# A change to a kernel

A Trainium2 kernel in Tile for eight cores. Each change is traced through the code before it is run; then its result is given, and at the end why.

## The inputs

From the reference program:

~~~python
kernel_name = 'mk_flamingo_gated_d1_seqx_r8_4a287d'
~~~

The reference program's inputs, by name, type and shape, before any split over the cores:

~~~text
x: bfloat16 [8, 128, 256]
ctx_2048: bfloat16 [8, 128, 256]
g_xattn: bfloat16 [1]
g_ffn: bfloat16 [1]
L0_xattn_ssm_kernel: bfloat16 [16, 256]
L0_xattn_D: bfloat16 [16]
L0_ffn_gating_w: bfloat16 [256, 8]
L0_ffn_w1: bfloat16 [8, 256, 1024]
L0_ffn_b1: bfloat16 [8, 1024]
L0_ffn_w2: bfloat16 [8, 1024, 256]
L0_ffn_b2: bfloat16 [8, 256]
~~~

## The kernel

This version passes the check below.

~~~python
import numpy as np
import ml_dtypes
from concourse import mybir
import concourse.bass as bass
BF = mybir.dt.bfloat16
F16 = mybir.dt.float16
F32 = mybir.dt.float32
U32 = mybir.dt.uint32
ALU = mybir.AluOpType
ACT = mybir.ActivationFunctionType
ALL = ("core_a", "core_b", "hbm")
CAP = 320
NT = 384
def input_shard_spec():
    return {
        "x": (None, ALL, None),
        "ctx_2048": (None, ALL, None),
        "L0_xattn_ssm_kernel": (ALL, None),
        "L0_xattn_D": (ALL,),
        "L0_ffn_w1": (ALL, None, None),
        "L0_ffn_b1": (ALL, None),
        "L0_ffn_w2": (ALL, None, None),
        "L0_ffn_b2": (ALL, None),
    }
def _consts():
    p = np.arange(128)
    return -(p[:, None] >= p[None, :]).astype(np.float32).astype(ml_dtypes.bfloat16)
def _consts16():
    iota = np.broadcast_to(np.arange(NT, dtype=np.float32), (128, NT))
    eye = np.eye(128, dtype=np.float32)
    return np.concatenate([eye, iota], axis=1).astype(np.float16)
def _consts32():
    p = np.arange(128, dtype=np.float32)
    last = np.where(p < CAP - 256, p + 257, 5000.0).astype(np.float32)
    cols = [p + 1, p + 129, last] + [np.full(128, i, np.float32) for i in range(8)]
    return np.stack(cols, axis=1).astype(np.float32)
def kernel(tc, ins, outs):
    with tc.manual_schedule():
        _body(tc, ins, outs)
def _body(tc, ins, outs):
    nc = tc.nc
    x, ctx = ins["x"], ins["ctx_2048"]
    kern, Dp = ins["L0_xattn_ssm_kernel"], ins["L0_xattn_D"]
    gw, w1, b1, w2, b2 = (ins["L0_ffn_" + k] for k in ("gating_w", "w1", "b1", "w2", "b2"))
    g1, g2 = ins["g_xattn"], ins["g_ffn"]
    out = outs[0]
    G = [list(range(8))]
    V, S, P, PE, SP = nc.vector, nc.scalar, nc.gpsimd, nc.tensor, nc.sync
    cbf = nc.inline_tensor(_consts(), name="cbf")
    c16 = nc.inline_tensor(_consts16(), name="c16")
    c32 = nc.inline_tensor(_consts32(), name="c32")
    with tc.sbuf_pool(name="sb", bufs=1) as sb, tc.psum_pool(name="ps", bufs=1) as ps:
        def st(shape, dt, name):
            return sb.tile(shape, dt, name=name)
        def pw(shape, dt, name):
            return ps.tile(shape, dt, name=name, tag="w", bufs=4)
        ring = [0]
        def pz(shape, dt, name):
            tags = ["x20", "x21", "lg", "dum", "w", "w", "w", "w"]
            t = tags[ring[0] % 8]
            ring[0] += 1
            return pw(shape, dt, name) if t == "w" else ps.tile(shape, dt, name=name, tag=t)
        xs, cs = st([128, 256], BF, "xs"), st([128, 256], BF, "cs")
        ds = st([128, 2], BF, "ds")
        DI = st([128, 2, 128], BF, "DI")
        gs = st([128, 2], BF, "gs")
        K = st([128, 128], BF, "K")
        K16 = st([128, 128 + NT], F16, "K16")
        K32 = st([128, 11], F32, "K32")
        Wg = st([128, 2, 8], F16, "Wg")
        T = st([128, 768], BF, "T")
        kp = st([1, 2, 384], BF, "kp")
        gt = st([128, 2, 8], BF, "gt")
        W1 = st([128, 2, 1024], BF, "W1")
        W1c = st([128, 2, 1024], BF, "W1c")
        cmb = st([128, 1024], BF, "cmb")
        TD = st([128, 2, 128], BF, "TD")
        W2 = st([128, 8, 256], BF, "W2")
        b1r = st([8, 128], BF, "b1r")
        b2b = st([128, 256], BF, "b2b")
        ones = st([128, 128], BF, "ones")
        I = st([128, 128], BF, "I")
        eps = st([128, 1], F32, "eps")
        mean1 = st([128, 128], BF, "mean1")
        hT = st([128, 8, CAP], BF, "hT")
        dum = ps.tile([128, 512], F32, name="dum", tag="dum")
        x2 = [ps.tile([128, 128], F32, name=f"x2{k}", tag=f"x2{k}") for k in range(2)]
        lg = ps.tile([128, 8], F32, name="lg", tag="lg")
        wm = st([128, 512], BF, "wm")
        def warm(n, cols=512):
            for _ in range(n):
                PE.matmul(dum[:, 0:cols], wm[:, 0:128], wm[:, 0:cols], start=True, stop=True)
        V.memset(wm[:], 0.0)
        V.memset(kp[:, :, 0:128], 0.0)
        V.memset(ones[:], 1.0)
        SP.dma_start(out=kp[0:1, :, 128:384], in_=kern[:, :].rearrange("(o h) l -> o h l", o=1))
        SP.dma_start(out=xs[:], in_=x[:, :, :].rearrange("b c l -> c b l"))
        SP.dma_start(out=cs[:], in_=ctx[:, :, :].rearrange("b c l -> c b l"))
        kps = kp[0:1, :, :]
        src = bass.AP(tensor=kps.tensor, offset=kps.offset + 128, ap=[list(kps.ap[0]), [-1, 128], [1, 640]])
        SP.dma_start(out=T[:, 0:640], in_=src)
        SP.dma_start(out=K32[:], in_=c32[:, :])
        SP.dma_start(out=K[:], in_=cbf[:, :])
        SP.dma_start(out=W1[:], in_=w1[0, :, :].rearrange("(k p) h -> p k h", p=128))
        SP.dma_start(out=K16[:], in_=c16[:, :])
        SP.dma_start(out=W2[:], in_=w2[0, :, :].rearrange("(k p) d -> p k d", p=128))
        SP.dma_start(out=b1r[:], in_=b1[0, :].rearrange("(k p) -> k p", p=128))
        SP.dma_start(out=b2b[:], in_=b2[0:1, :].broadcast_to([128, 256]))
        S.preload_act_table_set("natural_log_exp_and_others")
        P.dma_start(out=gs[:, 0:1], in_=g1[:].rearrange("(o h) -> o h", o=1).broadcast_to([128, 1]))
        P.dma_start(out=ds[:], in_=Dp[:].rearrange("(o h) -> o h", o=1).broadcast_to([128, 2]))
        P.affine_select(I[:], ones[:], pattern=[[-1, 128]], compare_op=ALU.is_equal, fill=0.0, base=0, channel_multiplier=1)
        P.dma_start(out=gt[:], in_=gw[:, :].rearrange("(k p) e -> p k e", p=128))
        P.dma_start(out=gs[:, 1:2], in_=g2[:].rearrange("(o h) -> o h", o=1).broadcast_to([128, 1]))
        V.memset(eps[:], 1e-5)
        V.memset(mean1[:], -1.0 / 256.0)
        gf = st([128, 2], F32, "gf")
        tg = st([128, 2], F32, "tg")
        def gate_a(k):
            c = slice(k, k + 1)
            V.tensor_scalar(gf[:, c], gs[:, c], 30.0, 2.0, ALU.min, ALU.mult)
            S.activation(gf[:, c], gf[:, c], ACT.Exp)
        def gate_b(k):
            c = slice(k, k + 1)
            V.tensor_scalar(gf[:, c], gf[:, c], 1.0, None, ALU.add)
            V.reciprocal(gf[:, c], gf[:, c])
            V.tensor_scalar(tg[:, c], gf[:, c], -2.0, 1.0, ALU.mult, ALU.add)
        bst = st([128, 6], F32, "bst")
        mv = st([128, 2], F32, "mv")
        rs = st([128, 1], F32, "rs")
        q = st([128, 256], BF, "q")
        cT = st([128, 2, 128], BF, "cT")
        xT = st([128, 2, 128], BF, "xT")
        qT = st([128, 2, 128], BF, "qT")
        def transposes(src_t):
            pt = pw([128, 2, 128], BF, "pt")
            for k in range(2):
                PE.transpose(pt[:, k, :], src_t[:, k * 128 : (k + 1) * 128], I[:])
            return pt
        warm(7)
        V.bn_stats(bst[:], xs[:])
        gate_a(0)
        V.bn_aggr(mv[:], bst[:])
        S.activation(rs[:], mv[:, 1:2], ACT.Ln, bias=eps[:])
        S.activation(rs[:], rs[:], ACT.Exp, scale=-0.5)
        gate_b(0)
        P.tensor_tensor(
            DI[:], I[:].unsqueeze(1).broadcast_to([128, 2, 128]), ds[:].unsqueeze(2).broadcast_to([128, 2, 128]), ALU.mult
        )
        ptc = transposes(cs)
        S.copy(cT[:], ptc[:])
        kv = [[st([128, 8, 8, 8], BF, f"kv{m}{h}") for h in range(2)] for m in range(2)]
        cTv = cT[:].rearrange("p m (h i b) -> p m h i b", h=2, b=8)
        def mkkv(m, h, eng):
            a = cTv[:, m, h].unsqueeze(2).broadcast_to([128, 8, 8, 8])
            bq = cTv[:, m, h].unsqueeze(1).broadcast_to([128, 8, 8, 8])
            eng.tensor_tensor(kv[m][h][:], a, bq, ALU.mult)
        TA = T[:].rearrange("p (h w) -> p h w", h=2)[:, :, 0:128]
        V.tensor_tensor(rs[:], rs[:], tg[:, 0:1], ALU.mult)
        mkkv(0, 0, V)
        V.tensor_scalar(q[:], xs[:], mv[:, 0:1], rs[:], ALU.subtract, ALU.mult)
        mkkv(1, 1, P)
        mkkv(0, 1, V)
        V.tensor_tensor(TD[:], TA, DI[:], ALU.add)
        mkkv(1, 0, V)
        V.tensor_scalar(gf[:, 1:2], gs[:, 1:2], 30.0, 2.0, ALU.min, ALU.mult)
        cm = pw([128, 8], F32, "cm")
        PE.matmul(cm[:], mean1[:], gt[:, 0, :], start=True, stop=False)
        PE.matmul(cm[:], mean1[:], gt[:, 1, :], start=False, stop=True)
        ptx = transposes(xs)
        ncs = st([128, 8], F32, "ncs")
        S.copy(ncs[:], cm[:])
        S.copy(xT[:], ptx[:])
        P.tensor_tensor(Wg[:], gt[:], ncs[:].unsqueeze(1).broadcast_to([128, 2, 8]), ALU.add)
        qTv = qT[:].rearrange("p m (h i b) -> p m h i b", h=2, b=8)
        Pm = [st([128, 8, 2, 8, 8], BF, f"Pm{l}") for l in range(2)]
        ysb = [[st([128, 8, 8, 8], BF, f"ysb{l}{h}") for h in range(2)] for l in range(2)]
        def kvf(m, h):
            return kv[m][h][:].rearrange("p i j b -> p (i j b)")
        def conv(l, h, part=(0, 1), y=None):
            if y is None:
                y = pw([128, 8, 8, 8], F32, "y")
            yf = y[:].rearrange("p i j b -> p (i j b)")
            steps = (
                [(DI[:, h, :], kvf(0, h)), (TA[:, h, :], kvf(0, h))]
                if l == 0
                else [(T[:, 384 * h + 128 : 384 * h + 256], kvf(0, h)), (TD[:, h, :], kvf(1, h))]
            )
            for k in part:
                PE.matmul(yf, steps[k][0], steps[k][1], start=(k == 0), stop=(k == 1))
            return y
        def qmul(l, h, y, act):
            src = y
            if act:
                S.copy(ysb[l][h][:], y[:])
                src = ysb[l][h]
            qq = qTv[:, l, h].unsqueeze(2).broadcast_to([128, 8, 8, 8])
            V.tensor_tensor(Pm[l][:, :, h], src[:], qq, ALU.mult)
        y00 = conv(0, 0, (0,))
        ptq = transposes(q)
        S.copy(qT[:], ptq[:])
        conv(0, 0, (1,), y00)
        y01 = conv(0, 1)
        y10 = conv(1, 0)
        y11 = conv(1, 1)
        S.copy(ysb[0][0][:], y00[:])
        S.activation(gf[:, 1:2], gf[:, 1:2], ACT.Exp)
        qmul(0, 1, y01, False)
        qq = qTv[:, 0, 0].unsqueeze(2).broadcast_to([128, 8, 8, 8])
        V.tensor_tensor(Pm[0][:, :, 0], ysb[0][0][:], qq, ALU.mult)
        xb = st([128, 256], BF, "xb")
        def lhs(l, i):
            return Pm[l][:, i].rearrange("p h j b -> p (h j b)")
        def project(l):
            for i in range(8):
                PE.matmul(x2[l][:], lhs(l, i), I[:], start=False, stop=(i == 7))
            for i in range(8):
                PE.matmul(lg[:], lhs(l, i), Wg[:, l, :], start=False, stop=(l == 1 and i == 7))
        for l in range(2):
            PE.matmul(x2[l][:], xT[:, l, :], I[:], start=True, stop=False)
            PE.matmul(lg[:], xT[:, l, :], Wg[:, l, :], start=(l == 0), stop=False)
        qmul(1, 0, y10, True)
        project(0)
        S.copy(ysb[1][1][:], y11[:])
        S.copy(xb[:, 0:128], x2[0][:])
        V.tensor_tensor(Pm[1][:, :, 1], ysb[1][1][:], qTv[:, 1, 1].unsqueeze(2).broadcast_to([128, 8, 8, 8]), ALU.mult)
        project(1)
        cw = []
        for k in range(2):
            c = pw([128, 512], F32, "cw")
            for j in range(2):
                PE.matmul(c[:], mean1[:], W1[:, j, k * 512 : k * 512 + 512], start=(j == 0), stop=(j == 1))
            cw.append(c)
        warm(1)
        bst2 = st([128, 2, 6], F32, "bst2")
        mv2 = st([128, 2], F32, "mv2")
        rs2 = st([128, 1], F32, "rs2")
        mx = st([128, 8], F32, "mx")
        ix = st([128, 8], U32, "ix")
        eq = st([128, 8, 2], BF, "eq")
        mk = st([128, 8], F32, "mk")
        nr = st([128, 8, 1], F32, "nr")
        io8 = K32[:, 3:11]
        oe = st([128, 3, 256], BF, "oe")
        P.memset(oe[64:128, 2, :], 0.0)
        gate_b(1)
        V.bn_stats(bst2[:, 0, :], xb[:, 0:128])
        V.max(mx[:], lg[:])
        S.copy(xb[:, 128:256], x2[1][:])
        V.bn_stats(bst2[:, 1, :], xb[:, 128:256])
        V.max_index(ix[:], mx[:], lg[:])
        V.bn_aggr(mv2[:], bst2[:])
        V.tensor_tensor(
            eq[:],
            io8.unsqueeze(2).broadcast_to([128, 8, 2]),
            ix[:, 0:2].unsqueeze(1).broadcast_to([128, 8, 2]),
            ALU.is_equal,
        )
        V.tensor_tensor(mk[:], eq[:, :, 0], eq[:, :, 1], ALU.add)
        S.activation(rs2[:], mv2[:, 1:2], ACT.Ln, bias=eps[:])
        S.activation(rs2[:], rs2[:], ACT.Exp, scale=-0.5)
        S.copy(cmb[:, 0:512], cw[0][:])
        S.copy(cmb[:, 512:1024], cw[1][:])
        def center(c, eng):
            cc_ = slice(256 * c, 256 * c + 256)
            eng.tensor_tensor(W1c[:, :, cc_], W1[:, :, cc_], cmb[:, cc_].unsqueeze(1).broadcast_to([128, 2, 256]), ALU.add)
        nb = st([128, 1], F32, "nb")
        E = st([128, 8], F32, "E")
        Sm = st([128, 1], F32, "Sm")
        E2 = st([128, 8], F32, "E2")
        den = st([128, 1], F32, "den")
        wt = st([128, 8, 1], F32, "wt")
        def weights():
            yield V.tensor_tensor(E2[:], E[:], mk[:], ALU.mult)
            yield V.reduce_sum(den[:], E2[:], axis=mybir.AxisListType.X)
            yield V.scalar_tensor_tensor(den[:], Sm[:], 1e-8, den[:], ALU.mult, ALU.add)
            yield V.reciprocal(den[:], den[:])
            yield V.tensor_scalar(wt[:, :, 0], E2[:], den[:], tg[:, 1:2], ALU.mult, ALU.mult)
        mr = st([128, 8, 2], BF, "mr")
        xr = st([128, 8, 256], BF, "xr")
        nrr = st([128, 8, 1], F32, "nrr")
        wr = st([128, 8, 1], F32, "wr")
        PIECES = [(4, 4), (2, 2), (0, 2)]
        NP = len(PIECES)
        sd = [st([128, 8, 32 * n], BF, f"sd{k}") for k, (_, n) in enumerate(PIECES)]
        rv = [st([128, 8, 32 * n], BF, f"rv{k}") for k, (_, n) in enumerate(PIECES)]
        fa = [st([128, n, 256], BF, f"fa{k}") for k, (_, n) in enumerate(PIECES)]
        fo = [st([128, 32 * n], BF, f"fo{k}") for k, (_, n) in enumerate(PIECES)]
        xo = [st([128, 32 * n], BF, f"xo{k}") for k, (_, n) in enumerate(PIECES)]
        outs_all = [mr[:], xr[:], nrr[:], wr[:]] + [t[:] for t in rv + fa]
        with tc.collective(replica_groups=G, shared_outs=outs_all, sems=5 + 2 * NP) as cc:
            a2a, ag = "R p S f -> S p R f", "R p f -> S p R f"
            tok = "R (c b) S f -> S (R c) b f"
            def send(k, dst, src, **kw):
                return cc.remote_dma_broadcast_einops(dst[:], src[:], remote_sem=cc.sems[k], **kw)
            def sendf(k, dst, src, **kw):
                d = dst[:].rearrange("p b l -> p (b l)").rearrange("p (s f) -> p s f", s=8)
                return cc.remote_dma_broadcast_einops(d, src[:], remote_sem=cc.sems[k], **kw)
            def recv(k, dst, n):
                cc.wait_inc(cc.sems[k], n, acquire=[dst[:]])
            xrv = xr[:].rearrange("p b (h f) -> p h b f", h=2)
            def sendx(h):
                return cc.remote_dma_broadcast_einops(
                    xrv[:, h], xb[:, h * 128 : h * 128 + 128], remote_sem=cc.sems[1 + 3 * h], repeat="R (c b) f -> S (R c) b f", sizes={"b": 8}
                )
            n1 = sendx(0)
            n4 = sendx(1)
            n0 = send(0, mr, eq, rearrange=tok, sizes={"b": 8})
            recv(0, mr, n0)
            I16, IO = K16[:, 0:128], K16[:, 128 : 128 + NT]
            incb = st([128, 8], BF, "incb")
            pe16 = st([128, 8], F16, "pe16")
            pos = st([128, 8], F32, "pos")
            ms = st([128, 8], F32, "ms")
            b1T = st([128, 8], F32, "b1T")
            posB = st([128, 1024], F16, "posB")
            pp = pw([128, 8], F32, "pp")
            V.tensor_tensor_scan(incb[:], mr[:, :, 0], mr[:, :, 1], 0.0, ALU.add, ALU.add)
            for k in range(2):
                PE.matmul(pp[:], K[:], mr[:, :, k], start=(k == 0), stop=False)
            PE.matmul(pp[:], ones[:], incb[:], start=False, stop=True)
            V.tensor_tensor(ms[:], mr[:, :, 0], mr[:, :, 1], ALU.add)
            V.tensor_scalar(nr[:, :, 0], mk[:], rs2[:], None, ALU.mult)
            V.tensor_copy(pos[:], pp[:])
            V.scalar_tensor_tensor(pe16[:], pos[:], 1.0, ms[:], ALU.add, ALU.mult)
            V.tensor_scalar(nb[:], mx[:, 0:1], rs2[:], -1.0, ALU.mult, ALU.mult)
            n2 = send(2, nrr, nr, rearrange=tok, sizes={"b": 8})
            b1p = pw([128, 8], BF, "b1p")
            PE.transpose(b1p[:], b1r[:], I[0:8, 0:8])
            V.tensor_copy(b1T[:], b1p[:])
            center(0, V)
            for c in (1, 2, 3):
                center(c, P)
            for hh in range(2):
                pr = pw([128, 512], F32, "pr")
                for r in range(4):
                    rr = hh * 4 + r
                    PE.matmul(pr[:, r * 128 : (r + 1) * 128], pe16[:, rr : rr + 1].broadcast_to([128, 128]), I16, start=True, stop=True)
                if hh == 0:
                    S.activation(E[:], lg[:], ACT.Exp, bias=nb[:], scale=rs2[:], accum_out=Sm[:])
                S.copy(posB[:, hh * 512 : hh * 512 + 512], pr[:])
            warm(2)
            for h, n in enumerate((n1, n4)):
                cc.wait_inc(cc.sems[1 + 3 * h], n, acquire=[xrv[:, h]])
            recv(2, nrr, n2)
            wid = [min(CAP, 128 * b + 128) for b in range(8)]
            Dt = [st([128, wid[b]], BF, f"D{b}") for b in range(8)]
            pb = [pw([128, CAP], F32, f"pb{k}") for k in range(2)]
            wsteps = weights()
            order = [7, 6, 5, 4, 3, 2, 0, 1]
            for j, b in enumerate(order):
                V.tensor_scalar(Dt[b][:], IO[:, 0 : wid[b]], pos[:, b : b + 1], nrr[:, b, :], ALU.is_equal, ALU.mult)
            def disp(j, k):
                b = order[j]
                PE.matmul(
                    pb[k][:, 0 : wid[b]], xr[:, b, k * 128 : (k + 1) * 128], Dt[b][:], start=(j == 0), stop=(j == 7)
                )
            for j in range(6):
                for k in range(2):
                    disp(j, k)
            for k in range(2):
                disp(6, k)
                disp(7, k)
            bT = st([128, 2, CAP], BF, "bT")
            V.tensor_copy(bT[:, 0, :], pb[0][:])
            S.copy(bT[:, 1, :], pb[1][:])
            pid = P.partition_id()
            xrf = xr[:].rearrange("p b l -> p (b l)")
            for k, (b0, n) in enumerate(PIECES):
                P.tensor_copy(xo[k][:], xrf[:, bass.ds(pid * (32 * n) + b0 * 256, 32 * n)])
            CT = st([128, 3, 1024], BF, "CT")
            b2T = st([128, 2], F32, "b2T")
            b2p = pz([128, 2], F32, "b2p")
            for k in range(2):
                PE.matmul(b2p[:, k : k + 1], b2b[0:1, k * 128 : k * 128 + 128], ones[0:1, 0:1], start=True, stop=True)
            S.copy(b2T[:], b2p[:])
            hps = {}
            def ffn1(m, k):
                if m not in hps:
                    hps[m] = pz([128, CAP], F32, "hp")
                PE.matmul(hps[m][:], W1c[:, k, m * 128 : (m + 1) * 128], bT[:, k, :], start=(k == 0), stop=(k == 1))
            def relu(m):
                if m % 2 == 0:
                    S.activation(hT[:, m, :], hps[m][:], ACT.Relu, bias=b1T[:, m : m + 1])
                else:
                    V.tensor_scalar(hT[:, m, :], hps[m][:], b1T[:, m : m + 1], 0.0, ALU.add, ALU.max)
            ffn1(0, 0)
            ffn1(1, 0)
            ffn1(0, 1)
            relu(0)
            ffn1(1, 1)
            relu(1)
            next(wsteps, None)
            next(wsteps, None)
            for m in range(2, 8):
                ffn1(m, 0)
                ffn1(m, 1)
                relu(m)
                if m % 2:
                    next(wsteps, None)
            n3 = send(3, wr, wt, rearrange=tok, sizes={"b": 8})
            recv(3, wr, n3)
            for k in (0, 2, 1):
                V.tensor_scalar(CT[:, k, 128 * k :], posB[:, 128 * k :], K32[:, k : k + 1], None, ALU.is_equal)
            def ffn2(s):
                op = pz([128, 256], F32, "op")
                for m in range(8):
                    PE.matmul(op[:], hT[:, m, s * 128 : (s + 1) * 128], W2[:, m, :], start=(m == 0), stop=(m == 7))
                V.tensor_tensor(oe[:, s, :], op[:], b2b[:], ALU.add)
            ffn2(0)
            oT = st([128, 2, 64], BF, "oT")
            for d in range(2):
                opT = pz([128, 64], F32, "opT")
                for m in range(8):
                    PE.matmul(opT[:], W2[:, m, d * 128 : d * 128 + 128], hT[:, m, 256:320], start=(m == 0), stop=(m == 7))
                S.activation(oT[:, d, :], opT[:], ACT.Identity, bias=b2T[:, d : d + 1])
            ffn2(1)
            oq = pz([64, 2, 128], BF, "oq")
            for d in range(2):
                PE.transpose(oq[:, d, :], oT[:, d, :], I[:])
            S.copy(oe[0:64, 2, :], oq[:].rearrange("p d f -> p (d f)"))
            cps = {}
            def comb(b, ss):
                use = [s for s in (0, 2, 1) if s <= b]
                if b not in cps:
                    cps[b] = pz([128, 256], F32, "cp")
                for s in ss:
                    if s in use:
                        PE.matmul(
                            cps[b][:], CT[:, s, b * 128 : (b + 1) * 128], oe[:, s, :], start=(s == use[0]), stop=(s == use[-1])
                        )
            def scale(b):
                k = [i for i, (b0, n) in enumerate(PIECES) if b0 <= b < b0 + n][0]
                j = (b - PIECES[k][0]) * 256
                o = sd[k][:].rearrange("p s f -> p (s f)")[:, j : j + 256]
                if b % 2 == 0:
                    S.mul(o, cps[b][:], wr[:, b, :])
                else:
                    V.tensor_scalar(o, cps[b][:], wr[:, b, :], None, ALU.mult)
            def total(k):
                fp = pz([128, 32 * PIECES[k][1]], F32, "fp")
                for r in range(8):
                    PE.matmul(fp[:], I[:], rv[k][:, r, :], start=(r == 0), stop=(r == 7))
                V.tensor_tensor(fo[k][:], fp[:], xo[k][:], ALU.add)
            def out_piece(k):
                total(k)
                n = sendf(5 + NP + k, fa[k], fo[k], repeat=ag)
                recv(5 + NP + k, fa[k], n)
            def give(k):
                n = send(5 + k, rv[k], sd[k], rearrange=a2a)
                recv(5 + k, rv[k], n)
            for b in (7, 6, 5, 4):
                comb(b, [0, 2])
            for b in (7, 6, 5, 4):
                comb(b, [1])
                scale(b)
            give(0)
            for b in (3, 2):
                comb(b, [0, 2, 1])
                scale(b)
            give(1)
            for b in (1, 0):
                comb(b, [0, 2, 1])
                scale(b)
            give(2)
            for k in range(NP):
                out_piece(k)
            for k, (b0, n) in enumerate(PIECES):
                (S, SP, SP)[k].dma_start(out=out[b0 : b0 + n, :, :].rearrange("b p l -> p b l"), in_=fa[k][:])
~~~

## The check

Each version is built for the chip and then run in the instruction-level simulator with its race detector on. The run must end, and the outputs must be finite and agree with the reference within bounds. A version can fail by a data race, a semaphore race, a deadlock, NaN or inf, wrong values, a read of memory that it has not written, or a refusal by the build. The simulator fills memory that was never written with NaN and refuses most reads of bytes that still belong to an earlier tile. Tile gives a tile its slot at its first write; tiles of one tag take their slots in the order in which the code first writes them, while other ready work may be reordered; a deadlock over slots is found when the kernel is built.

## Change 1, to the kernel above

~~~diff
--- before.py
+++ after.py
@@ -2,6 +2,7 @@
 import ml_dtypes
 from concourse import mybir
 import concourse.bass as bass
+from concourse.replica_groups import get_cc_xor_peer_info
 BF = mybir.dt.bfloat16
 F16 = mybir.dt.float16
 F32 = mybir.dt.float32
@@ -280,12 +281,11 @@
         xr = st([128, 8, 256], BF, "xr")
         nrr = st([128, 8, 1], F32, "nrr")
         wr = st([128, 8, 1], F32, "wr")
-        PIECES = [(4, 4), (2, 2), (0, 2)]
+        PIECES = [(6, 2), (4, 2), (2, 2), (0, 2)]
         NP = len(PIECES)
         sd = [st([128, 8, 32 * n], BF, f"sd{k}") for k, (_, n) in enumerate(PIECES)]
         rv = [st([128, 8, 32 * n], BF, f"rv{k}") for k, (_, n) in enumerate(PIECES)]
         fa = [st([128, n, 256], BF, f"fa{k}") for k, (_, n) in enumerate(PIECES)]
-        fo = [st([128, 32 * n], BF, f"fo{k}") for k, (_, n) in enumerate(PIECES)]
         xo = [st([128, 32 * n], BF, f"xo{k}") for k, (_, n) in enumerate(PIECES)]
         outs_all = [mr[:], xr[:], nrr[:], wr[:]] + [t[:] for t in rv + fa]
         with tc.collective(replica_groups=G, shared_outs=outs_all, sems=5 + 2 * NP) as cc:
@@ -315,20 +315,18 @@
             b1T = st([128, 8], F32, "b1T")
             posB = st([128, 1024], F16, "posB")
             pp = pw([128, 8], F32, "pp")
+            V.tensor_scalar(nr[:, :, 0], mk[:], rs2[:], None, ALU.mult)
+            V.tensor_scalar(nb[:], mx[:, 0:1], rs2[:], -1.0, ALU.mult, ALU.mult)
             V.tensor_tensor_scan(incb[:], mr[:, :, 0], mr[:, :, 1], 0.0, ALU.add, ALU.add)
             for k in range(2):
                 PE.matmul(pp[:], K[:], mr[:, :, k], start=(k == 0), stop=False)
             PE.matmul(pp[:], ones[:], incb[:], start=False, stop=True)
             V.tensor_tensor(ms[:], mr[:, :, 0], mr[:, :, 1], ALU.add)
-            V.tensor_scalar(nr[:, :, 0], mk[:], rs2[:], None, ALU.mult)
             V.tensor_copy(pos[:], pp[:])
             V.scalar_tensor_tensor(pe16[:], pos[:], 1.0, ms[:], ALU.add, ALU.mult)
-            V.tensor_scalar(nb[:], mx[:, 0:1], rs2[:], -1.0, ALU.mult, ALU.mult)
             n2 = send(2, nrr, nr, rearrange=tok, sizes={"b": 8})
             b1p = pw([128, 8], BF, "b1p")
             PE.transpose(b1p[:], b1r[:], I[0:8, 0:8])
-            V.tensor_copy(b1T[:], b1p[:])
-            center(0, V)
             for c in (1, 2, 3):
                 center(c, P)
             for hh in range(2):
@@ -350,6 +348,8 @@
             order = [7, 6, 5, 4, 3, 2, 0, 1]
             for j, b in enumerate(order):
                 V.tensor_scalar(Dt[b][:], IO[:, 0 : wid[b]], pos[:, b : b + 1], nrr[:, b, :], ALU.is_equal, ALU.mult)
+            V.tensor_copy(b1T[:], b1p[:])
+            center(0, V)
             def disp(j, k):
                 b = order[j]
                 PE.matmul(
@@ -402,11 +402,14 @@
             recv(3, wr, n3)
             for k in (0, 2, 1):
                 V.tensor_scalar(CT[:, k, 128 * k :], posB[:, 128 * k :], K32[:, k : k + 1], None, ALU.is_equal)
-            def ffn2(s):
-                op = pz([128, 256], F32, "op")
-                for m in range(8):
+            def ffn2(s, ms=range(8), op=None):
+                if op is None:
+                    op = pz([128, 256], F32, "op")
+                for m in ms:
                     PE.matmul(op[:], hT[:, m, s * 128 : (s + 1) * 128], W2[:, m, :], start=(m == 0), stop=(m == 7))
-                V.tensor_tensor(oe[:, s, :], op[:], b2b[:], ALU.add)
+                if ms[-1] == 7:
+                    V.tensor_tensor(oe[:, s, :], op[:], b2b[:], ALU.add)
+                return op
             ffn2(0)
             oT = st([128, 2, 64], BF, "oT")
             for d in range(2):
@@ -414,10 +417,11 @@
                 for m in range(8):
                     PE.matmul(opT[:], W2[:, m, d * 128 : d * 128 + 128], hT[:, m, 256:320], start=(m == 0), stop=(m == 7))
                 S.activation(oT[:, d, :], opT[:], ACT.Identity, bias=b2T[:, d : d + 1])
-            ffn2(1)
             oq = pz([64, 2, 128], BF, "oq")
+            op1 = ffn2(1, range(0, 5))
             for d in range(2):
                 PE.transpose(oq[:, d, :], oT[:, d, :], I[:])
+            ffn2(1, range(5, 8), op1)
             S.copy(oe[0:64, 2, :], oq[:].rearrange("p d f -> p (d f)"))
             cps = {}
             def comb(b, ss):
@@ -438,32 +442,49 @@
                 else:
                     V.tensor_scalar(o, cps[b][:], wr[:, b, :], None, ALU.mult)
             def total(k):
-                fp = pz([128, 32 * PIECES[k][1]], F32, "fp")
+                w = 32 * PIECES[k][1]
+                fp = pz([128, w], F32, "fp")
                 for r in range(8):
                     PE.matmul(fp[:], I[:], rv[k][:, r, :], start=(r == 0), stop=(r == 7))
-                V.tensor_tensor(fo[k][:], fp[:], xo[k][:], ALU.add)
-            def out_piece(k):
-                total(k)
-                n = sendf(5 + NP + k, fa[k], fo[k], repeat=ag)
-                recv(5 + NP + k, fa[k], n)
+                V.tensor_tensor(flat(k)[:, 0:w], fp[:], xo[k][:], ALU.add)
+            def flat(k):
+                return fa[k][:].rearrange("p b l -> p (b l)")
             def give(k):
                 n = send(5 + k, rv[k], sd[k], rearrange=a2a)
                 recv(5 + k, rv[k], n)
-            for b in (7, 6, 5, 4):
-                comb(b, [0, 2])
-            for b in (7, 6, 5, 4):
+            head = (7, 6, 5, 4)
+            for ss in ([0], [2]):
+                for b in head:
+                    comb(b, ss)
+            for b in head:
                 comb(b, [1])
                 scale(b)
-            give(0)
-            for b in (3, 2):
+                if b % 2 == 0:
+                    give((7 - b) // 2)
+            for b in (3, 2, 1, 0):
                 comb(b, [0, 2, 1])
                 scale(b)
-            give(1)
-            for b in (1, 0):
-                comb(b, [0, 2, 1])
-                scale(b)
-            give(2)
+                if b % 2 == 0:
+                    give((7 - b) // 2)
             for k in range(NP):
-                out_piece(k)
+                total(k)
+            for arm in tc.SwitchCoreId([mybir.EngineType.Pool], n=128):
+                rank = arm.logical % 8
+                if rank:
+                    to = get_cc_xor_peer_info(arm.logical, rank)
+                    for k, (_, n) in enumerate(PIECES):
+                        w = 32 * n
+                        cc.remote_dma(
+                            flat(k)[:, rank * w : rank * w + w],
+                            flat(k)[:, 0:w],
+                            remote_sem=cc.sems[5 + NP + k],
+                            pid=to.peer_pid,
+                            routing_id=to.peer_routing_id,
+                            dma_engine_mask=to.peer_dma_mask,
+                        )
+                else:
+                    incs = sum(get_cc_xor_peer_info(arm.logical + r, r).peer_dma_mask.bit_count() for r in range(1, 8))
+                    for k in range(NP):
+                        cc.wait_inc(cc.sems[5 + NP + k], incs, acquire=[fa[k][:]])
             for k, (b0, n) in enumerate(PIECES):
-                (S, SP, SP)[k].dma_start(out=out[b0 : b0 + n, :, :].rearrange("b p l -> p b l"), in_=fa[k][:])
+                SP.dma_start(out=out[b0 : b0 + n, :, :].rearrange("b p l -> p b l"), in_=fa[k][:])
~~~

### Trace

1. Hunks, in order.
 - Import of `get_cc_xor_peer_info`.
 - `PIECES` goes from three to four pieces of two blocks, so `NP` = 4. `sems=5 + 2 * NP` goes from 11 to 13, and `fo` is removed.
 - `nr` and `nb` move ahead of the scan on V. `b1T` and `center(0, V)` move behind the `Dt` loop (tag "w", `W1c` columns 0:256).
 - `ffn2` can be split. `oq` is requested before `op1` (`pz` ring).
 - The `comb` order and the `give` indices change. `total` writes `flat(k)[:, 0:w]`.
 - The last all-gather becomes `remote_dma` inside `SwitchCoreId` (sems 9..12). All output DMAs go to SP.

2. Pieces. Every w is 64.
 - `sd[k]` is [128, 8, 64], which flattens to 512 columns. For b=7, j = (7-6)*256 = 256, ending at 512; for b=6, j = 0.
 - `give((7 - b) // 2)` yields 0 at b=6, 1 at b=4, 2 at b=2 and 3 at b=0. Each comes after both blocks of its piece are scaled.
 - `xo[k]` reads `xrf` from pid*64 + b0*256. At pid 7, b0 6 this is 448+1536 = 1984, ending at 2048, exactly the row of `xr`.
 - The sems are 0..4, then 5..8 for `give` and 9..12 for the gather; 13 are requested. No index is shared.

3. Moved V work.
 - `nr` needs `mk` and `rs2`, and `nb` needs `mx` and `rs2`; all are written before the collective. `send(2, ...)` still follows `nr`, and the `E` activation still follows `nb`.

4. Does the later `b1T` copy close a slot cycle?
 - The "w" order is cw0, cw1, pp, b1p, pr0, pr1, pb0, pb1, over four slots. pb1 takes whichever slot is free; at worst its first matmul needs `b1p` released.
 - The release is `V.tensor_copy(b1T[:], b1p[:])`, which now stands behind eight `Dt` writes on V. Those need `pos`, `nrr` and `IO`.
 - `pos` comes from pp, and `nrr` from `recv(2, ...)`, whose send was issued earlier. None needs pb1. At worst the PE waits longer, but no cycle forms.
 - `center(0, V)` writes `W1c[:, :, 0:256]`, read first by `ffn1(0, 0)` and `ffn1(1, 0)`, which come later in the code. `b1T` is read first by `relu(0)`, also later.

5. The `pz` ring.
 - b2p x20, hp0 x21, hp1 lg, hp2 dum, hp3..hp6 w, hp7 x20, op(0) x21, opT lg and dum. Then `oq` w and `op1` w, in swapped request order.
 - Slots go by first write. `op1` is written first by `range(0, 5)`, then `oq` by the transposes; both fit in four slots once the `relu` calls free them.
 - Next, cp7 w, cp6 w, cp5 x20, cp4 x21, cp3 lg, cp2 dum, cp1 w, cp0 w. cp1 and cp0 need op1 and oq read by `V.tensor_tensor(oe...)` and `S.copy(oe[0:64...])`. Both precede the head combs that finish on slices 1 and 2, so these releases do not wait on cp1. The fp tiles take w, w, x20, x21 after the `scale` reads.

6. Does splitting the group in `ffn2(1)` lose a partial sum?
 - m=0 carries `start`, m=7 `stop`. The two transposes between m=4 and m=5 write `oq`, another live tile and so another bank.
 - By the Trainium skill on PSUM, a clear covers only the bank written. The sum survives. `ms[-1] == 7` is false for `range(0, 5)` and true for `range(5, 8)`, so the add runs once, at the end.

7. Comb groups.
 - For b=7, `use` = [0, 2, 1]: the first loop opens at s=0, the second adds s=2, the third stops at s=1. Four groups stay open in four tiles.
 - For b=1, `use` = [0, 1]; for b=0, [0] both starts and stops. All three `oe` slices are written earlier in the code.

8. The new gather, by core.
 - Core 3: `rank` = 3, and the xor peer of 3 by 3 is 0. It sends `flat(k)[:, 0:64]` into core 0's columns 192:256. Core 7 fills 448:512.
 - Core 0 has its own sum in 0:64. The eight column ranges are disjoint and cover 512, in the `(s f)` order of the removed `sendf`.
 - The source is written by `total(k)` on V, before the send in the code and on a tracked tile.
 - Operand widths agree: 64 columns, BF to BF. `V.tensor_tensor` reads one PSUM input, `fp`, and one SBUF input.

9. Counts on core 0.
 - `incs` sums mask populations for r = 1..7, calling the peer function as each sender calls it: `arm.logical + r` with xor r. For arm 0 that is cores 1..7; for arm 120, cores 121..127, inside n=128.
 - The Trainium skill on DMA says a DMA's participating engines each post an increment after their data. A sum over the senders' masks is therefore the full count if `remote_dma` increments once per engine in its mask; that body is not printed.
 - Each piece has its own sem, so another piece's increments cannot fill the wait.
 - `acquire=[fa[k][:]]` covers all bytes, and the SP output DMA of `fa[k]` follows it.

10. What do cores 1..7 hold?
 - Core 1 writes `fa[k]` only in columns 0:64, and no one sends to it. Yet `SP.dma_start(out=out[b0 : b0 + n...], in_=fa[k][:])` runs on every core.
 - Its columns 64:512 are unwritten, and its `out` receives the NaN filling. Columns 0:64 hold core 1's share, at rank 0's position.
 - That is fatal if every core's `out` is compared or if the DMA's read is itself refused. It is harmless if the single replicated result is taken from the first core. Which core's `out` is compared, and whether a copy of filler is refused, is not printed.

11. Races on those cores.
 - Nothing remote lands in their `fa`. Local sends and the output DMA both only read it. Core 0's `total` writes 0:64 only, away from the remote ranges.

12. Weighing.
 - Slots, groups, counts, shapes and order all close. The riskiest new access is the output DMA of partly unwritten `fa[k]` on cores 1..7. No line closes it there; on core 0 the `wait_inc` with `acquire` does.
 - The printed lines give a complete, ordered and finite result on core 0, the one core addressed as root. The forecast is a narrow pass. NaN in the outputs of the other cores is the strongest alternative, followed by a refused read of unwritten bytes.

Verdict before the run: it passes the check (chance of passing: 54 in 100).

### Result

The version read memory that it had not written, or went out of bounds.

~~~text
concourse.bass_interp.WorkerFailure: Worker process crashed during simulation: 2 (exit code 1), 3 (exit code 1), 4 (exit code 1), 5 (exit code 1), 6 (exit code 1), 7 (exit code 1), 8 (exit code 1)
Worker 2 raised RuntimeError: Attempt to read data for sbuf tensor fa0_323 (id: 78) accessed memory that's partially uninitialized
(The other workers' errors are in this exception's `raised`, and on stderr.)
~~~

## Trying a fix

Step 10 found it: workers 2 to 8 are likely cores 1 to 7, and `fa0_323` is their `fa[0]`, unwritten in columns 64:512. Skipping their output DMA would leave `out` unwritten; restoring the broadcast for all four pieces fills it on every core, and needs `fo` as source.

~~~diff
--- before.py
+++ after.py
@@ -287,4 +287,5 @@
         rv = [st([128, 8, 32 * n], BF, f"rv{k}") for k, (_, n) in enumerate(PIECES)]
         fa = [st([128, n, 256], BF, f"fa{k}") for k, (_, n) in enumerate(PIECES)]
+        fo = [st([128, 32 * n], BF, f"fo{k}") for k, (_, n) in enumerate(PIECES)]
         xo = [st([128, 32 * n], BF, f"xo{k}") for k, (_, n) in enumerate(PIECES)]
         outs_all = [mr[:], xr[:], nrr[:], wr[:]] + [t[:] for t in rv + fa]
@@ -447,7 +448,5 @@
                 for r in range(8):
                     PE.matmul(fp[:], I[:], rv[k][:, r, :], start=(r == 0), stop=(r == 7))
-                V.tensor_tensor(flat(k)[:, 0:w], fp[:], xo[k][:], ALU.add)
-            def flat(k):
-                return fa[k][:].rearrange("p b l -> p (b l)")
+                V.tensor_tensor(fo[k][:], fp[:], xo[k][:], ALU.add)
             def give(k):
                 n = send(5 + k, rv[k], sd[k], rearrange=a2a)
@@ -469,22 +468,6 @@
             for k in range(NP):
                 total(k)
-            for arm in tc.SwitchCoreId([mybir.EngineType.Pool], n=128):
-                rank = arm.logical % 8
-                if rank:
-                    to = get_cc_xor_peer_info(arm.logical, rank)
-                    for k, (_, n) in enumerate(PIECES):
-                        w = 32 * n
-                        cc.remote_dma(
-                            flat(k)[:, rank * w : rank * w + w],
-                            flat(k)[:, 0:w],
-                            remote_sem=cc.sems[5 + NP + k],
-                            pid=to.peer_pid,
-                            routing_id=to.peer_routing_id,
-                            dma_engine_mask=to.peer_dma_mask,
-                        )
-                else:
-                    incs = sum(get_cc_xor_peer_info(arm.logical + r, r).peer_dma_mask.bit_count() for r in range(1, 8))
-                    for k in range(NP):
-                        cc.wait_inc(cc.sems[5 + NP + k], incs, acquire=[fa[k][:]])
+                n = sendf(5 + NP + k, fa[k], fo[k], repeat=ag)
+                recv(5 + NP + k, fa[k], n)
             for k, (b0, n) in enumerate(PIECES):
                 SP.dma_start(out=out[b0 : b0 + n, :, :].rearrange("b p l -> p b l"), in_=fa[k][:])
~~~

Each core now pushes its 64 columns of `fo[k]` to all eight, so every `fa[k]` has 512 written columns, and `recv` orders the output DMA behind the returned count. The separate source cannot be overwritten by rank 0's share. Sems 9 to 12 stay distinct, and `fo` adds only 512 bytes per partition. The remaining risk is a fault in the reordered work that the failed read hid; the slot and group steps make that small. Chance of passing: 90 in 100.

The patched version passed the check.

The run confirms that `fa` is complete on every core, with the other hunks in place; the patched version was not run on a chip. The patch cures the fault. It gives up the one-way sends to core 0 and the in-place sum in `flat(k)`, and leaves the import of `get_cc_xor_peer_info` unused. The four pieces, the moved V work, the `ffn2` split and the `comb` order stay, none of them tested alone.

## Why change 1 failed

The rule that decides the case is printed in the check: "a read of memory that it has not written" fails. It holds on each core by itself, whichever core's `out` is compared. Before the change, `sendf(..., repeat=ag)` made every core a receiver, so the whole of `fa[k]` was written ahead of the unconditional output DMA.

On a chip the DMA would not be refused: it would copy stale bytes into `out` on cores 1 to 7. Whether anything compares those outputs is not printed.

The trace in hindsight. Step 10 found the exact lines and counted the unwritten columns correctly, then left the question open: "whether a copy of filler is refused, is not printed". It is printed: the check lists such a read among the failures. The read is unconditional on cores 1 to 7, on every schedule, so which core's `out` is compared could not rescue the version. Step 10's statement that core 1's `out` "receives the NaN filling" is also false: the simulator refuses the read, so no filler is copied. Step 12 nevertheless called this the riskiest access and forecast a pass, with NaN as the main alternative and the refusal second.

Step 9 examined the wait on core 0 only. Here `cc.wait_inc` declares a coming count, behind which `acquire` orders the output DMA, and the join pads the other arms up to the largest total. Neither the count nor the padding writes bytes on cores 1 to 7.

The order of first writes in steps 4 and 5 recounts correctly, and the patched version, which keeps it, passes.

To carry over. When an all-to-all gather is replaced by sends to one root, list for every non-root core which bytes of the destination are written before each read of it that the core runs. A `dma_start` there that reads SBUF bytes not yet written fails the check even if that core's output is never compared.
